# A change to a kernel

A Trainium2 kernel in raw Bass. Each change is traced through the code before it is run; then its result is given, and at the end why.

## The inputs

From the reference program:

~~~python
kernel_name = 'mk_gnn_resnorm_d2_gnn_r8_0943e0'
~~~

The reference program's inputs, by name, type and shape:

~~~text
x: float32 [12500, 64]
src: int32 [200000]
dst: int32 [200000]
edge_attr_32: float32 [200000, 32]
L0_gnn_u: float32 [1]
L0_gnn_W1f: float32 [96, 128]
L0_gnn_b1f: float32 [128]
L0_gnn_W2f: float32 [128, 64]
L0_gnn_b2f: float32 [64]
L0_gnn_W1p: float32 [96, 128]
L0_gnn_b1p: float32 [128]
L0_gnn_W2p: float32 [128, 64]
L0_gnn_b2p: float32 [64]
L0_gnn_Wc1: float32 [128, 128]
L0_gnn_bc1: float32 [128]
L0_gnn_Wc2: float32 [128, 64]
L0_gnn_bc2: float32 [64]
L1_gnn_Wl0: float32 [64, 64]
L1_gnn_bl0: float32 [64]
L1_gnn_Wr0: float32 [64, 64]
L1_gnn_Wl1: float32 [64, 64]
L1_gnn_bl1: float32 [64]
L1_gnn_Wr1: float32 [64, 64]
~~~

## The kernel

This version passes the check below. Parts that the changes do not touch are left out, as marked.

~~~python
from contextlib import ExitStack
import concourse.bass as bass
from concourse import mybir
F32 = mybir.dt.float32
I32 = mybir.dt.int32
F16 = mybir.dt.float16
BF16 = mybir.dt.bfloat16
ALU = mybir.AluOpType
ACT = mybir.ActivationFunctionType
AX_X = mybir.AxisListType.X
P = 128
N = 12500
E = 200000
D = 64
# ... lines 15 to 22 left out
W = 64
NW = N + W
BLOCKS = -(-N // P)
NP = BLOCKS * P
SBG = 15
SBS = 14
PEG = SBG * SBS
SPAN = 512
NA = N + SPAN
POOLG = 13
AHEAD = 4
INDEXED = 40
TABLE = PEG + SBS * POOLG
RANKED = PEG // 2
# ... lines 37 to 43 stand in the diff
NB = 3
ROWS = 12800
PARTS = 4
ZCOLS = ROWS * D // P // PARTS
# ... lines 48 to 56 left out
def build(nc, x, src, dst, ea, W1f, b1f, W2f, b2f, W1p, b1p, W2p, b2p, Wc1, bc1, Wc2, bc2,
          Wl0, bl0, Wr0, Wl1, bl1, Wr1, out):
    future = [nc.dram_tensor(f"future{q}", [ROWS, D], F32).ap() for q in range(TILES)]
    xT = nc.dram_tensor("xT", [D, NW], F32).ap()
    x1 = nc.dram_tensor("x1", [NP, D], F32).ap()
# ... lines 62 to 67 stand in the diff
            return ctx.enter_context(nc.sbuf_tensor(name, shape, dt))
        stage = [ExitStack()]
        def tmp(name, shape, dt=F32):
            return stage[0].enter_context(nc.sbuf_tensor(name, shape, dt))
        stage_sems = []
        def tsem(name):
            stage_sems.append(stage[0].enter_context(nc.semaphore(name)))
            return stage_sems[-1]
# ... lines 76 to 87 left out
        def sem(name):
            return ctx.enter_context(nc.semaphore(name))
        bank = [ps(f"bank{i}", [P, 512]) for i in range(8)]
# ... lines 91 to 98 stand in the diff
        ones = sb("ones", [P, D])
        window = sb("window", [P, W])
        window_i = sb("window_i", [P, W], I32)
        dump = sb("dump", [P, 1])
# ... lines 103 to 105 left out
        iota16 = sb("iota16", [P, SPAN], F16)
# ... lines 107 to 123 left out
        src_i = sb("src_i", [P, TABLE + POOLG, TILES], I32)
# ... lines 125 to 127 left out
        base_i = sb("base_i", [1, TABLE], I32)
# ... lines 129 to 132 left out
        keys = sb("keys", [P, PEG, 3, TILES], F16)
        rank16 = sb("rank16", [P, PEG, TILES], F16)
        meta = sb("meta", [P, SBS + 1, 2, BLOCKS], F16)
# ... lines 136 to 141 stand in the diff
        s_iota = sem("s_iota")
        def row(v):
            return v.rearrange("(a n) -> a n", a=1)
        def col1(v):
            return v.rearrange("(n a) -> n a", a=1)
        WEIGHTS = [
            (w1px[0:D, :], W1p[0:D, :]), (w1px[D:D + 1, :], row(b1p)), (w1fx[:, :], W1f[0:D, :]),
            (w1pe[W:W + DE, :], W1p[D:D + DE, :]), (w2f[:, :], W2f), (w2p[:, :], W2p),
            (b2frow[:, :], row(b2f).to_broadcast([P, D])), (b2pcol[:, :], col1(b2p)),
            (wc1[:, :], Wc1), (bc1col[:, :], col1(bc1)), (wc2[:, :], Wc2), (bc2col[:, :], col1(bc2)),
            (wlr[:, 0, 0:D], Wl0), (wlr[:, 0, D:2 * D], Wr0), (wlr[:, 1, 0:D], Wl1), (wlr[:, 1, D:2 * D], Wr1),
            (blrow[:, 0, :], row(bl0).to_broadcast([CP, D])), (blrow[:, 1, :], row(bl1).to_broadcast([CP, D])),
# ... lines 154 to 163 left out
        blk16 = tmp("blk16", [98, 3, GROUP], F16)
        iota_i = tmp("iota_i", [P, SPAN], I32)
# ... lines 166 to 184 left out
        (s_float, s_ext, s_rel, s_turn, s_turned, s_rowt, s_row, s_clear, s_centre, s_wt, s_wtc, s_wc,
         sA_zero, sA_t, sA_T) = [tsem(f"set{i}") for i in range(15)]
        sA_zeroed = sem("sA_zeroed")
        sA_pad = sem("sA_pad")
        s_blki = tsem("s_blki")
        s_blk16 = tsem("s_blk16")
        s_blkst = tsem("s_blkst")
        s_off = tsem("s_off")
        s_offb = tsem("s_offb")
        s_key = tsem("s_key")
        s_pad = sem("s_pad")
        s_idx = [tsem(f"s_idx{i}") for i in range(2)]
        sA_x = [tsem(f"sA_x{i}") for i in range(XPARTS)]
        sA_xT = [tsem(f"sA_xT{i}") for i in range(XPARTS)]
        with nc.Block() as block:
# ... lines 200 to 216 left out
            def _(pool):
                nc.gpsimd.memset(ident[:, :], 0.0).then_inc(s_iota, 1)
# ... lines 219 to 223 left out
                nc.gpsimd.iota(dump_i[:, :], pattern=[[0, 1]], base=N, channel_multiplier=1).then_inc(s_iota, 1)
                nc.gpsimd.iota(iota_i[:, :], pattern=[[1, SPAN]], base=1, channel_multiplier=0).then_inc(s_iota, 1)
# ... lines 226 to 234 left out
                nc.gpsimd.tensor_copy(dump[:, :], dump_i[:, :]).then_inc(s_const, 1)
                nc.gpsimd.tensor_copy(iota16[:, :], iota_i[:, :])
                def clear_table(q):
                    part = future[q].rearrange("(h p r) d -> h p (r d)", h=PARTS, p=P)
                    for h in range(PARTS):
                        pool.dma_start(part[h].rearrange("p (k n) -> p k n", k=ZREP),
                                       zero[:, :].unsqueeze(1).to_broadcast([P, ZREP, ZCOLS // ZREP])).then_inc(sA_zeroed, 16)
                pool.wait_ge(sA_zero, 1)
                pool.dma_start(xT[:, N:NW], zero[0:D, 0:W]).then_inc(sA_pad, 16)
                pool.dma_start(x1[N:NP, :], zero[0:NP - N, 0:D]).then_inc(sA_pad, 16)
                pool.dma_start(h1[N:NP, :], zero[0:NP - N, 0:D]).then_inc(sA_pad, 16)
# ... lines 246 to 257 left out
                pool.memset(cnt[:, N:NW], 0.0).then_inc(s_clear, 1)
                pool.wait_ge(sA_pad, 48)
            @block.scalar
            def _(act):
# ... lines 262 to 270 left out
                for c in range(CHUNKS):
                    act.wait_ge(sA_t, c + 1)
                    act.copy(natural(xT_all[:, c * CH:(c + 1) * CH]), slots(bank[c % 2][0:D, 0:CH])).then_inc(sA_T, 1)
            @block.tensor
            def _(pe):
# ... lines 276 to 309 left out
                pe.matmul(bank[4][:, 0:PEG], triu[0:1, :], off[:, :], start=True, stop=True).then_inc(s_offb, 1)
# ... lines 311 to 314 left out
                pe.transpose(bank[6][0:D, 2 * H:3 * H], wc2[:, :], ident[:, :]).then_inc(s_wt, 1)
# ... lines 316 to 318 left out
                pe.matmul(bank[7][0:1, D:2 * D], bc2col[:, :], centre[:, :], start=True, stop=True).then_inc(s_wc, 1)
            @block.vector
            def _(dve):
# ... lines 322 to 344 left out
                dve.tensor_tensor(centre[:, :], ident[0:D, 0:D], mean[:, :], ALU.subtract).then_inc(s_centre, 1)
# ... lines 346 to 349 left out
                for c, size in enumerate(LOADS):
                    for to in (rel, src_i):
                        dve.wait_ge(s_turn, k + 1)
                        t = bank[2 + k % 2][:, 0:TILES * size].rearrange("p (q g) -> p q g", q=TILES)
# ... lines 354 to 357 left out
                dve.memset(src_i[:, GROUPS:TABLE + POOLG, :], 0)
                dve.memset(rel[:, GROUPS:TABLE, :], -1.0e6)
                dve.memset(meta[:, :, :, :], 0.0)
                dve.memset(one16[:, :], 1.0)
                dve.memset(keep[:, :], 1.0).then_inc(s_key, 1)
# ... lines 363 to 368 stand in the diff
                dve.tensor_copy(base0[:, 0:GROUPS], bank[4][0:1, 0:GROUPS]).then_inc(s_turned, 1)
                dve.tensor_copy(spans[:, :], bank[5][0:1, 0:GROUPS]).then_inc(s_row, 1)
                dve.wait_ge(s_row, 1)
# ... lines 372 to 377 left out
                dve.tensor_scalar(rounds_i[:, :], more_i[:, :], 1, None, ALU.add).then_inc(s_row, 1)
                dve.wait_ge(s_turned, 10)
                dve.tensor_copy(base[:, :], base0[:, :])
                first = base0[:, 0:PEG].rearrange("a (s g) -> a s g", s=SBS)
                dve.tensor_tensor(off[:, :].rearrange("a (s g) -> a s g", s=SBS), first,
                                  first[:, :, 0:1].to_broadcast([1, SBS, SBG]), ALU.subtract).then_inc(s_off, 1)
# ... lines 384 to 386 left out
                dve.tensor_scalar(keys[:, :, 1, :], part_k[:, :, :], 1, None, ALU.add)
                dve.wait_ge(s_offb, 1)
                dve.tensor_tensor(drel[:, :, :], rel[:, 0:PEG, :], bank[4][:, 0:PEG].unsqueeze(2).to_broadcast([P, PEG, TILES]),
                                  ALU.add).then_inc(s_key, 1)
                dve.wait_ge(s_key, 4)
                dve.tensor_scalar(bad[:, :, :], drel[:, :, :], float(SPAN), 200.0, ALU.is_ge, ALU.mult).then_inc(s_key, 1)
                dve.tensor_scalar(keys[:, :, 2, :], drel[:, :, :], 1.0, 600.0, ALU.add, ALU.min)
                dve.wait_ge(s_key, 5)
                dve.scalar_tensor_tensor(out=keys[:, :, 0, :], in0=bad[:, :, :], scalar=1.0, in1=part_i[:, :, :],
                                         op0=ALU.add, op1=ALU.add)
                dve.wait_ge(s_wt, 1)
                dve.tensor_copy(wc2T[:, :], bank[6][0:D, 2 * H:3 * H]).then_inc(s_wtc, 1)
                turned = bank[6][0:D, 0:4 * D].rearrange("p (l a d) -> p l a d", l=2, a=2)
# ... lines 400 to 402 left out
                dve.tensor_copy(wc2c[:, :], bank[7][:, 0:D])
                dve.tensor_copy(xc[D:D + 1, :], bank[7][0:1, D:2 * D])
# ... lines 405 to 512 left out
        def windows(dve, done):
            dve.tensor_scalar(base_i[:, :], base[:, :], float(N), None, ALU.min).then_inc(done, 1)
# ... lines 515 to 520 left out
        with nc.Fori(0, rounds) as r:
            with nc.Block() as block:
                @block.sync
                def _(sp):
# ... lines 525 to 528 left out
                    def step(g, pair, b, early, ranked):
                        if ranked(0):
# ... lines 531 to 533 left out
                            sp.dma_start(blkb[:, b, :], row_g.to_broadcast([BLOCKS, GROUP])).then_inc(s_blk[b], 16)
# ... lines 535 to 537 left out
                        at = sp.value_load(base_i[0:1, g:g + 1] if isinstance(g, int)
# ... lines 539 to 542 left out
                        sp.dma_start(xwin[:, b, :], xT[:, bass.DynSlice(at, W)]).then_inc(s_win[b], 16)
                    over_groups(sp, step)
                @block.gpsimd
                def _(pool):
                    def gathers(b):
                        for q in range(TILES):
                            pool.indirect_dma_start(
                                out=gbuf[:, b, q, :], out_offset=None, in_=x[:, :],
                                in_offset=bass.IndirectOffsetOnAxis(ap=gidx[:, b, q:q + 1], axis=0)).then_inc(s_gat[b], 16)
                    def scatters(g, b):
# ... lines 553 to 560 left out
                        for q in range(TILES):
                            pool.indirect_dma_start(
                                out=future[q][:, :],
                                out_offset=bass.IndirectOffsetOnAxis(ap=sidx[:, b, q:q + 1], axis=0),
                                in_=sbuf[:, b, q, :], in_offset=None, compute_op=ALU.add).then_inc(s_sc[q], 16)
# ... lines 566 to 583 left out
                def _(dve):
# ... lines 585 to 588 left out
                    dve.memset(meta[:, :, :, :], 0.0).then_inc(s_meta, 1)
# ... lines 590 to 596 left out
                    dve.tensor_scalar(srcm[:, :, :], src_i[:, 0:GROUPS, :], dump[:, 0:1], None, ALU.subtract).then_inc(s_prep, 1)
# ... lines 598 to 600 left out
                    dve.tensor_scalar(srcm[:, :, :], srcm[:, :, :], dump[:, 0:1], None, ALU.add).then_inc(s_prep, 1)
# ... lines 602 to 604 left out
                    def add_sums(g):
                        at = dve.value_load(base_i[0:1, g:g + 1] if isinstance(g, int)
# ... lines 607 to 611 left out
                        dve.tensor_tensor(v, v, psS[:, 0:W], ALU.add).then_inc(s_acc, 1)
                        v = cnt[:, bass.DynSlice(at, W)]
                        dve.tensor_tensor(v, v, psS[0:D, W:2 * W], ALU.add).then_inc(s_acc, 1)
                    def messages(g, b):
                        dve.wait_ge(s_M, g + 1)
                        dve.tensor_tensor(msg[:, b, :, :], psM[:, 0:TILES * D].rearrange("p (q d) -> p q d", q=TILES),
                                          b2frow[:, :].unsqueeze(1).to_broadcast([P, TILES, D]),
                                          ALU.add).then_inc(s_msb, 1)
                        dve.wait_ge(s_away, g + 1)
                        dve.wait_ge(s_eu, 4 * g + 4)
                        dve.scalar_tensor_tensor(out=pick[:, b, :], in0=later[:, b, :], scalar=1.0, in1=away[:, b, :],
                                                 op0=ALU.is_equal, op1=ALU.mult).then_inc(s_pick, 1)
# ... lines 624 to 626 left out
                        dve.tensor_scalar(sidx[:, b, :], pick[:, b, :], dump[:, 0:1], None, ALU.add).then_inc(s_sidx, 1)
                    def front(g, b):
                        dve.tensor_copy(skey[:, b, :], col(srcm, g)).then_inc(s_sm, 1)
                        dve.tensor_tensor(comb[:, b, :, 0:W], window_b,
                                          col(rel, g).unsqueeze(2).to_broadcast([P, TILES, W]),
                                          ALU.is_equal).then_inc(s_oh, 1)
                        dve.wait_ge(s_sm, g + 1)
                        dve.tensor_scalar(away[:, b, :], skey[:, b, :], dump[:, 0:1], None, ALU.subtract).then_inc(s_away, 1)
                    front(0, 0)
                    def count_members(k, pair, b):
# ... lines 637 to 639 left out
                        dve.tensor_scalar(member[:, :], blkb[:, b, :], lane[0:BLOCKS, :], None, ALU.is_equal).then_inc(s_member, 1)
                        if not (isinstance(k, int) and k == 0):
                            dve.tensor_tensor(carry[:, :], count[:, GROUP - 1:GROUP],
                                              keep[0:BLOCKS, k:k + 1] if isinstance(k, int)
                                              else keep[0:BLOCKS, bass.DynSlice(k, 1)], ALU.mult).then_inc(s_carry, 1)
                            dve.wait_ge(s_carry, k)
                        dve.wait_ge(s_member, k + 1)
                        dve.tensor_tensor_scan(count[:, :], member[:, :], member[:, :], carry[:, :],
                                               ALU.add, ALU.max).then_inc(s_count, 1)
# ... lines 649 to 654 left out
                    def places(k):
                        at = slice(k, k + 1) if isinstance(k, int) else bass.DynSlice(k, 1)
# ... lines 657 to 660 left out
                        dve.tensor_copy(keyf[:, :, :], keys[:, at, :, :].rearrange("p a c q -> p (a c) q")).then_inc(s_keyf, 1)
# ... lines 662 to 665 left out
                        for q in range(TILES):
                            dve.tensor_scalar(place[:, q, :], iota16[:, 0:P], rk[:, q:q + 1], None,
                                              ALU.is_equal).then_inc(s_place, 1)
                        dve.wait_ge(s_keyf, k + 1)
                        for q in range(TILES):
                            for c in range(2):
                                dve.tensor_scalar(value[:, q, c, :], iota16[:, 0:BLOCKS], keyf[:, 0, q:q + 1],
                                                  keyf[:, c + 1, q:q + 1], ALU.is_equal, ALU.mult).then_inc(s_place, 1)
                    meta_v = meta[:, :, :, :].rearrange("p s c b -> p (s c b)")
                    def keep_places(k):
                        at = dve.value_load(sbcol[0:1, k:k + 1] if isinstance(k, int)
# ... lines 677 to 680 left out
                        dve.tensor_tensor(v, v, psK, ALU.add).then_inc(s_meta, 1)
# ... lines 682 to 715 left out
                def _(act):
                    def summed(g, b):
# ... lines 718 to 720 left out
                        act.copy(sbuf[:, b, :, :], psD[:, 0:TILES * D].rearrange("p (q d) -> p q d", q=TILES)).then_inc(s_sb, 1)
                    def step(g, pair, b, early, ranked):
# ... lines 723 to 725 left out
                        act.copy(featT[0:W + DE, b, :], psT[0:W + DE, :]).then_inc(s_stk, 1)
                        act.wait_ge(s_W, g + 1)
                        act.copy(wwin[0:W, b, :], psW).then_inc(s_wwin, 1)
                        act.wait_ge(s_X, g + 1)
                        act.copy(srcT[0:D, b, :], psX[0:D, :]).then_inc(s_srcT, 1)
# ... lines 731 to 743 left out
                def _(pe):
                    def sums(g, b, ranked):
                        if not (isinstance(g, int) and g == 0):
                            pe.wait_ge(s_acc, 2 * g)
                        if ranked(2):
                            pe.wait_ge(s_rk, g)
                        if ranked(1):
                            pe.wait_ge(s_own, g + 1)
                            v = own[:, b, :].rearrange("k (p q) -> k q p", q=TILES)
                            for q in range(TILES):
                                last = pe.matmul(psRk[:, q:q + 1], v[:, q, :], one16[0:BLOCKS, :], start=True, stop=True)
                            last.then_inc(s_RK, 1)
                        pe.wait_ge(s_hp, g + 1)
                        for q in range(TILES):
                            pe.matmul(psS[:, 0:W], hidp[:, b, q * P:(q + 1) * P], comb[:, b, q, 0:W],
                                      start=(q == 0), stop=(q == TILES - 1))
                        for q in range(TILES):
                            last = pe.matmul(psS[0:D, W:2 * W], ones[:, :], comb[:, b, q, 0:W],
                                             start=(q == 0), stop=(q == TILES - 1))
                        last.then_inc(s_S, 1)
# ... lines 764 to 843 left out
                    sums(GROUPS - 1, 0, lambda back: False)
# ... lines 845 to 854 left out
        x1_c = x1[0:N, :].rearrange("(c p q) d -> c p (q d)", p=CP, q=CQ)
        h1_c = h1[0:N, :].rearrange("(c p q) d -> c p (q d)", p=CP, q=CQ)
        out_c = out.rearrange("(c p q) d -> c p (q d)", p=CP, q=CQ)
        future_c = [f[0:N, :].rearrange("(c p q) d -> c p (q d)", p=CP, q=CQ) for f in future]
# ... lines 859 to 867 left out
        def per_node(t):
            return t.unsqueeze(2).to_broadcast([CP, CQ, D])
        fut = tmp("fut", [CP, NB, TILES, CQ * D])
        fsum, past, flow, hidc, xT_b, yc, sq, var, rows, spread_b = buffers(
            "c", ("fsum", CP, CQ * D), ("past", D, CH), ("flow", 2 * D, CH), ("hidc", H, CH), ("xTb", D + 1, CH),
            ("yc", CP, CQ * D), ("sq", CP, CQ * D), ("var", CP, CQ), ("rows", CP, CQ * D), ("spread", D, CH))
        ranked = tmp("ranked", [P, PEG, TILES])
# ... lines 875 to 881 stand in the diff
        c_xT = [tsem(f"c_xT{b}") for b in range(NB)]
        c_st = [tsem(f"c_st{b}") for b in range(NB)]
        c_inv_st = [tsem(f"c_inv_st{b}") for b in range(NB)]
        psP, psFu, psH, psO, psTr, psC = bank[0:6]
        psI = bank[6:8]
        with nc.Block() as block:
# ... lines 888 to 908 left out
            def _(pool):
                def sum_tables(c):
# ... lines 911 to 914 left out
                    pool.tensor_tensor(fsum[:, b, :], fut[:, b, 0, :], fut[:, b, 1, :], ALU.add).then_inc(c_s1, 1)
                    pool.wait_ge(c_s1, c + 1)
                    pool.tensor_tensor(fsum[:, b, :], fsum[:, b, :], fut[:, b, 2, :], ALU.add).then_inc(c_s2, 1)
                    pool.wait_ge(c_s2, c + 1)
                    pool.tensor_tensor(fsum[:, b, :], fsum[:, b, :], fut[:, b, 3, :], ALU.add).then_inc(c_sum, 1)
# ... lines 920 to 925 left out
            def _(dve):
                dve.memset(xT_b[D:D + 1, :, :], 1.0).then_inc(c_ones, 1)
                dve.tensor_single_scalar(ranked[:, :, :], rank16[:, :, :], float(P), ALU.is_le).then_inc(c_left, 1)
# ... lines 929 to 931 left out
                dve.tensor_scalar(rel[:, 0:PEG, :], rel[:, 0:PEG, :], float(W), None, ALU.add).then_inc(c_left, 1)
                dve.wait_ge(c_left, 3)
                dve.scalar_tensor_tensor(out=rel[:, 0:PEG, :], in0=placed[:, :, :], scalar=-1.0e6, in1=rel[:, 0:PEG, :],
                                         op0=ALU.mult, op1=ALU.add).then_inc(c_left, 1)
                dve.wait_ge(c_left, 4)
                dve.tensor_reduce(most[:, :], rel[:, :, :].rearrange("p g q -> p (g q)"), AX_X, ALU.max).then_inc(c_left, 1)
                def leftover():
# ... lines 939 to 941 left out
                    dve.tensor_single_scalar(mostrow[:, 1:2], mostrow[:, 0:1], float(W), ALU.is_ge).then_inc(c_left, 1)
                    dve.tensor_scalar(mostrow[:, 2:3], rounds_i[:, :], -1.0, None, ALU.add).then_inc(c_left, 1)
# ... lines 944 to 948 left out
                def past_side(c):
# ... lines 950 to 953 left out
                    dve.scalar_tensor_tensor(out=past[:, b, :], in0=chunk(cnt, c), scalar=b2pcol[:, 0:1],
                                             in1=psP[0:D, 0:CH], op0=ALU.mult, op1=ALU.add).then_inc(c_past, 1)
# ... lines 956 to 972 left out
                def variance(c):
# ... lines 974 to 977 left out
                    dve.tensor_reduce(var[:, b, :], by_slot(sq[:, b, :]), AX_X, ALU.add).then_inc(c_var, 1)
# ... lines 979 to 986 left out
                    dve.tensor_tensor(by_slot(rows[:, b, :]), by_slot(yc[:, b, :]), per_node(var[:, b, :]),
                                      ALU.mult).then_inc(c_rows, 1)
                stages(None, past_side, past_mean, leaky, None, variance, normal)
# ... lines 990 to 995 stand in the diff
                    act.wait_ge(c_F, c + 1)
                    act.copy(natural(flow[D:2 * D, c % NB, :]), slots(psFu[0:D, 0:CH])).then_inc(c_fT, 1)
                def hidden(c):
# ... lines 999 to 1002 left out
                def centred(c):
# ... lines 1004 to 1009 left out
                    act.copy(yc[:, b, :], psO[0:CP, 0:CQ * D]).then_inc(c_yc, 1)
# ... lines 1011 to 1014 left out
                def turned(c):
                    act.wait_ge(c_T, c + 1)
                    act.copy(natural(chunk(acc[D:2 * D, :], c)), slots(psTr[0:D, 0:CH])).then_inc(c_x1T, 1)
                def keep_inverse(c):
# ... lines 1019 to 1022 left out
                    if c >= NB:
                        act.wait_ge(*stored(c_inv_st, c))
                    act.copy(natural(spread_b[:, c % NB, :]), slots(psI[c % 2][0:D, 0:CH])).then_inc(c_spread, 1)
                def spread(c):
# ... lines 1027 to 1035 stand in the diff
                    pe.matmul(psP[0:D, 0:CH], w2p[:, :], chunk(acc, c), start=True, stop=True).then_inc(c_P, 1)
                    if c >= 1:
                        pe.wait_ge(c_max, c)
                    v = natural(chunk(cnt[0:1, :], c))
                    for q in range(CQ):
                        last = pe.transpose(psC[0:CP, q:q + 1], v[:, q, :], ident[0:1, 0:1])
                    last.then_inc(c_C, 1)
                def spread_inverse(c):
# ... lines 1044 to 1046 left out
                    for q in range(CQ):
                        last = pe.transpose(psI[c % 2][0:D, q * CP:(q + 1) * CP], inv[:, c, q:q + 1].to_broadcast([CP, D]),
                                            ident[0:CP, 0:CP])
# ... lines 1050 to 1053 left out
                    for q in range(CQ):
                        last = pe.transpose(psFu[0:D, q * CP:(q + 1) * CP], fsum[:, c % NB, q * D:(q + 1) * D],
                                            ident[0:CP, 0:CP])
# ... lines 1057 to 1074 left out
                def turn_back(c):
# ... lines 1076 to 1078 left out
                    for q in range(CQ):
                        last = pe.transpose(psTr[0:D, q * CP:(q + 1) * CP], rows[:, c % NB, q * D:(q + 1) * D],
                                            ident[0:CP, 0:CP])
# ... lines 1082 to 1084 left out
                pe.wait_ge(c_yc, CHUNKS)
                pe.transpose(psO[0:1, 0:P], most[:, 0:1], ident[:, :]).then_inc(c_mostT, 1)
        next_stage()
# ... lines 1088 to 1094 stand in the diff
            at = same.index(m)
            return same[at - 1] - (POOLG if at == 0 else 0)
        ADDS = POOLG + 3
        for layer in range(2):
            oneh = tmp(f"oneh{layer}", [P, 4, TILES, W])
# ... lines 1100 to 1109 stand in the diff
            edge_sems.clear()
            def lsem(name):
                return esem(L + name)
            t_gat = [sem(f"{L}gat{m}") for m in range(POOLG)]
            t_ggat = [sem(f"{L}ggat{q}") for q in range(TILES)]
            t_prep = lsem("prep")
            t_nidx = lsem("nidx")
            t_open = lsem("open")
            t_open2 = lsem("open2")
            t_one = lsem("one")
            t_S = lsem("S")
            t_acc = lsem("acc")
            t_xf = [lsem(f"xf{b}") for b in range(3)]
            t_hi = lsem("hi")
            t_rest = lsem("rest")
            t_mid = lsem("mid")
            t_x = lsem("x")
            t_metaf = lsem("metaf")
# ... lines 1128 to 1148 stand in the diff
                        for m in range(POOLG):
                            if m == 0:
                                pool.wait_ge(t_nidx, i + 1)
                            pool.wait_ge(t_S, POOLG * i + (m + 1))
                            for q in range(TILES):
                                pool.wait_ge(t_at, BLOCKS * i + max((TILES * m + q) * BLOCKS // (TILES * POOLG) - AHEAD, 0) + 1)
                                pool.sem_inc(t_open, 1)
                                pool.indirect_dma_start(
                                    out=gb1[:, m, q, :], out_offset=None, in_=frm[:, :],
                                    in_offset=bass.IndirectOffsetOnAxis(ap=nidx[:, i % 2, m, q:q + 1], axis=0)).then_inc(t_gat[m], 16)
                @block.vector
                def _(dve):
                    def indices(i):
                        dve.tensor_copy(nidx[:, i % 2, :, :], src_i[:, POOLG * i + PEG:POOLG * i + PEG + POOLG, :]).then_inc(t_nidx, 1)
                    dve.sem_inc(t_acc, ADDS)
                    indices(0)
                    dve.tensor_copy(window[:, :], window_i[:, :]).then_inc(t_prep, 1)
                    dve.tensor_copy(base[:, :], base0[:, :]).then_inc(t_prep, 1)
# ... lines 1167 to 1173 stand in the diff
                        dve.tensor_tensor(xf[:, c % 3, :, :], xf[:, c % 3, :, :], pieces[:, own_b, 0:D],
                                          ALU.subtract).then_inc(t_rest, 1)
                        dve.wait_ge(t_mid, c + 1)
# ... lines 1177 to 1191 stand in the diff
                        dve.tensor_tensor(oneh[:, ONE_SLOT[m], :, :], window_b,
                                          rel[:, POOLG * i + PEG + m, :].unsqueeze(2).to_broadcast([P, TILES, W]),
                                          ALU.is_equal).then_inc(t_one, 1)
                    def add_window(at, ps_v, width, i, n):
                        dve.wait_ge(t_acc, ADDS * i + (n + ADDS))
                        v = acc[0:D, bass.DynSlice(at, width)]
                        dve.tensor_tensor(v, v, ps_v, ALU.add).then_inc(t_acc, 1)
# ... lines 1199 to 1232 stand in the diff
                    for c in range(BLOCKS // XB):
                        own_b = slice(c * XB, (c + 1) * XB)
                        act.wait_ge(t_xf[c % 3], 16 * (c // 3 + 1))
# ... lines 1236 to 1267 stand in the diff
                        k = before(SUM_SLOT, m)
                        pe.wait_ge(t_acc, ADDS * i + ((k + 1 + ADDS) if k >= 0 else (k + POOLG + 1)))
# ... lines 1270 to 1288 stand in the diff
                    @block.gpsimd
                    def _(pool):
                        with pool.Fori(0, length) as g:
                            pool.wait_ge(t_nidx, g + 1)
                            pool.sem_inc(t_open, 1)
                            for q in range(TILES):
                                pool.indirect_dma_start(
                                    out=gb1[:, 0, q, :], out_offset=None, in_=frm[:, :],
                                    in_offset=bass.IndirectOffsetOnAxis(ap=nidx[:, 0, 0, q:q + 1], axis=0)).then_inc(t_ggat[q], 16)
                    @block.vector
                    def _(dve):
                        dve.sem_inc(t_acc, 1)
                        dve.tensor_scalar(window[:, :], window[:, :], float(W), None, ALU.add).then_inc(t_prep, 1)
                        dve.tensor_scalar(base[:, :], base[:, :], float(W), None, ALU.add).then_inc(t_prep, 1)
                        dve.wait_ge(t_prep, 2)
                        dve.tensor_scalar(base_i[:, :], base[:, :], float(N), None, ALU.min).then_inc(t_prep, 1)
                        dve.wait_ge(t_prep, 3)
                        with dve.Fori(0, length) as g:
                            dve.tensor_copy(nidx[:, 0, 0, :], src_i[:, bass.DynSlice(g, 1), :].rearrange(
                                "p a q -> p (a q)")).then_inc(t_nidx, 1)
                            dve.tensor_tensor(oneh[:, 0, :, :], window_b,
                                              rel[:, bass.DynSlice(g, 1), :].rearrange(
                                                  "p a q -> p (a q)").unsqueeze(2).to_broadcast([P, TILES, W]),
                                              ALU.is_equal).then_inc(t_one, 1)
                            at = dve.value_load(base_i[0:1, bass.DynSlice(g, 1)], min_val=0, max_val=N)
# ... lines 1314 to 1320 stand in the diff
                            pe.wait_ge(t_one, g + 1)
                            pe.wait_ge(t_acc, g + 1)
                            for q in range(TILES):
# ... lines 1324 to 1330 stand in the diff
            next_stage()
            h_b, hsq, norm, rows = buffers(
                L, ("h", CP, CQ * D), ("hsq", CP, CQ * D), ("norm", CP, CQ), ("rows", CP, CQ * D))
            if layer == 1:
# ... lines 1335 to 1337 left out
            (u_scaled, u_A, u_h, u_hsq, u_n, u_max, u_inv, u_rows, u_T, u_hT, u_y, u_tot, u_mean, u_yc,
             u_ysq, u_sd, u_rs, u_last) = [tsem(f"{L}u{i}") for i in range(18)]
            u_res = [tsem(f"{L}res{b}") for b in range(NB)]
            u_st = [tsem(f"{L}st{b}") for b in range(NB)]
            u_inv_ld = [tsem(f"{L}inv{b}") for b in range(NB)]
            inv_b, = buffers(L + "i", ("inv", D, CH))
            psA = bank[0:2]
            psTr = bank[2:4]
            with nc.Block() as block:
                @block.sync
                def _(sp):
# ... lines 1349 to 1362 left out
                    if layer == 0:
# ... lines 1364 to 1379 left out
                if layer == 1:
                    @block.gpsimd
                    def _(pool):
# ... lines 1383 to 1386 left out
                        def residual(c):
# ... lines 1388 to 1392 left out
                            pool.tensor_tensor(y[:, b, :], rows[:, b, :], res[:, b, :], ALU.add).then_inc(u_y, 1)
# ... lines 1394 to 1403 left out
                def _(dve):
                    def combine(c):
# ... lines 1406 to 1409 left out
                        dve.tensor_tensor(by_slot(h_b[:, b, :]), by_slot(psA[c % 2][0:CP, 0:CQ * D]),
                                          blrow[:, layer, :].unsqueeze(1).to_broadcast([CP, CQ, D]),
                                          ALU.add).then_inc(u_h, 1)
# ... lines 1413 to 1426 left out
                    def mean_y(c):
# ... lines 1428 to 1431 left out
                        dve.tensor_reduce(tot[:, b, :], by_slot(y[:, b, :]), AX_X, ALU.add).then_inc(u_tot, 1)
# ... lines 1433 to 1449 left out
                def _(act):
# ... lines 1451 to 1460 left out
                    def turned(c):
                        act.wait_ge(u_T, c + 1)
                        act.copy(natural(chunk(acc[D:2 * D, :], c)), slots(psTr[c % 2][0:D, 0:CH])).then_inc(u_hT, 1)
# ... lines 1464 to 1522 left out
~~~

## The check

Each version is built for the chip and then run in the instruction-level simulator with its race detector on. The run must end, and the outputs must be finite and agree with the reference within bounds. A version can fail by a data race, a semaphore race, a deadlock, NaN or inf, wrong values, a read of memory that it has not written, or a refusal by the build. The simulator fills memory that was never written with NaN and refuses most reads of bytes that still belong to an earlier tile. The race detector takes semaphore waits and drains, with what follows from them, as order. Queue order serves between TensorE's matmuls and transposes, except in the row-tile case below; on another engine it does not order a compute instruction's write after an earlier compute instruction's read, whatever the distance. It also counts as data races, when nothing orders them, two engines on one PSUM bank and 32-partition quadrant, reads included; two matmuls from different row tiles of one tiling mode into one bank and quadrant; and two Pool instructions in which different Q7 cores both read or both write the same 16 partitions, the cores being counted from each operand's start partition. A wait on an engine's compute instruction covers its earlier compute instructions. Most reads of SBUF or PSUM bytes last written under another tensor's name are refused, padding included.

## Change 1, to the kernel above

~~~diff
--- before.py
+++ after.py
@@ -37,7 +37,13 @@
 XB = 7
 XPCS = 3
 RING = 7
-AR = 3
+AR = 2
+LEAD = 8
+DR = 14
+PW = XPCS * 64
+STEPS = SBS * BLOCKS
+CHUNKED = STEPS // RING
+MID = 4
 CH = 500
 CP, CQ = 125, 4
 CHUNKS = N // CH
@@ -62,6 +68,7 @@
     h1 = nc.dram_tensor("h1", [NP, D], F32).ap()
     invT = nc.dram_tensor("invT", [D, N], F32).ap()
     blkrow = nc.dram_tensor("blkrow", [PEG, GROUP], F16).ap()
+    lanes = nc.dram_tensor("lanes", [SBS, BLOCKS, P], F16).ap()
     ctx = ExitStack()
     with ctx:
         def sb(name, shape, dt=F32):
@@ -91,8 +98,8 @@
         acc = sb("acc", [P, NA])
         wide = sb("wide", [P, NW])
         cnt = wide[0:D, :]
-        parts16 = wide[:, 0:(BLOCKS * XPCS + 1) * D // 2].bitcast(BF16)
-        pieces = parts16[:, 0:BLOCKS * XPCS * D].rearrange("p (b k) -> p b k", b=BLOCKS)
+        parts16 = wide[:, 0:BLOCKS * XPCS * D // 2].bitcast(BF16)
+        pieces = parts16.rearrange("p (b k) -> p b k", b=BLOCKS)
         ident = sb("ident", [P, P])
         mean = sb("mean", [D, D])
         triu = sb("triu", [P, P])
@@ -136,6 +143,8 @@
         sbcol = sb("sbcol", [1, PEG], I32)
         keep = sb("keep", [P, PEG])
         lane = sb("lane", [P, 1])
+        lane1 = sb("lane1", [P, 1])
+        ident16 = sb("ident16", [P, P], F16)
         one16 = sb("one16", [P, 1], F16)
         s_const = sem("s_const")
         s_weights = sem("s_weights")
@@ -363,6 +372,8 @@
                 dve.wait_ge(s_key, 1)
                 dve.memset(keep[:, :].rearrange("p (s g) -> p s g", s=SBS)[:, :, 0:1], 0.0)
                 dve.tensor_scalar(lane[:, :], dump[:, :], -float(N), None, ALU.add)
+                dve.tensor_scalar(lane1[:, :], dump[:, :], 1.0 - float(N), None, ALU.add)
+                dve.tensor_copy(ident16[:, :], ident[:, :])
                 dve.memset(rel[0:OVERLAP // TILES, GROUPS - 1, :], -1.0e6).then_inc(s_turned, 1)
                 dve.wait_ge(s_rowt, 1)
                 dve.memset(base0[:, GROUPS:TABLE], 0.0)
@@ -875,7 +886,9 @@
         placed = tmp("placed", [P, PEG, TILES])
         most = tmp("most", [P, 1])
         mostrow = tmp("mostrow", [1, 4])
+        lane16 = tmp("lane16", [BLOCKS, SBS, P], F16)
         (c_left, c_mostT) = [tsem(f"c_left{i}") for i in range(2)]
+        (c_turned, c_lane, c_lane_st) = [tsem(f"c_lane{i}") for i in range(3)]
         (c_ones, c_s1, c_s2, c_sum, c_P, c_C, c_past, c_max, c_inv, c_I, c_flow, c_F, c_fT, c_H, c_hb, c_hc, c_O, c_yc,
          c_sq, c_var, c_sd, c_rs, c_rows, c_T, c_x1T, c_spread) = [tsem(f"c_{i}") for i in range(26)]
         c_fut = [tsem(f"c_fut{b}") for b in range(NB)]
@@ -990,6 +1003,13 @@
                 leftover()
             @block.scalar
             def _(act):
+                act.wait_ge(c_turned, 1)
+                for k in range(4):
+                    n = min(4, SBS - 4 * k)
+                    act.copy(lane16[:, 4 * k:4 * k + n, :],
+                             bank[1 + k][0:BLOCKS, 0:n * P].rearrange("b (s p) -> b s p", s=n)).then_inc(c_lane, 1)
+                act.wait_ge(c_lane, 4)
+                act.dma_start(lanes.rearrange("s b p -> b s p"), lane16[:, :, :]).then_inc(c_lane_st, 16)
                 def future_side(c):
                     if c >= NB:
                         act.wait_ge(c_H, c - NB + 1)
@@ -1027,9 +1047,15 @@
                     hidden(c)
                     keep_inverse(c)
                 stages(None, None, future_side, spread, centred, deviation, None, turned)
+                act.wait_ge(c_lane_st, 16)
             @block.tensor
             def _(pe):
+                for i in range(SBS):
+                    last = pe.matmul(bank[1 + i // 4][0:BLOCKS, (i % 4) * P:(i % 4 + 1) * P], meta[:, i, 0, :],
+                                     ident16[:, :], start=True, stop=True)
+                last.then_inc(c_turned, 1)
                 pe.wait_ge(c_ones, 1)
+                pe.wait_ge(c_lane, 4)
                 def past_side(c):
                     if c >= 1:
                         pe.wait_ge(c_past, c)
@@ -1088,7 +1114,7 @@
         passes = nc.values_load(passes_i[0:1, 0:1], min_val=1, max_val=N // W + 1)
         length = nc.values_load(length_i[0:1, 0:1], min_val=1, max_val=GROUPS)
         ONE_SLOT = [0, 1, 2, 3] * 3 + [2]
-        SUM_SLOT = [0, 1, 2] * 4 + [1]
+        SUM_SLOT = [0, 1] * 6 + [0]
         TAKE = [15 * m // 2 + 5 for m in range(POOLG)]
         def before(slots_, m):
             same = [k for k in range(POOLG) if slots_[k] == slots_[m]]
@@ -1100,10 +1126,11 @@
             gb1 = tmp(f"gb{layer}", [P, POOLG, TILES, D])
             nidx = tmp(f"nidx{layer}", [P, 2, POOLG, TILES], I32)
             xf = tmp(f"xf{layer}", [P, 3, XB, D])
+            laneb = tmp(f"laneb{layer}", [P, 3, RING, P], F16)
             at_src = tmp(f"at_src{layer}", [P, 2, RING, P], BF16)
-            at_dst = tmp(f"at_dst{layer}", [P, RING, SPAN], BF16)
-            dense = tmp(f"dense{layer}", [P, AR, SPAN], BF16)
-            metaf = tmp(f"metaf{layer}", [P, 2, BLOCKS])
+            at_dst = tmp(f"at_dst{layer}", [P, DR, SPAN], BF16)
+            rows16 = tmp(f"rows16{layer}", [P, AR, 2, 4 * D], BF16)
+            metaf = tmp(f"metaf{layer}", [P, BLOCKS])
             midsum = tmp(f"midsum{layer}", [D, SPAN])
             frm = (x1, h1)[layer]
             L = f"L{layer}_"
@@ -1128,21 +1155,35 @@
             t_at = lsem("at")
             t_A = lsem("A")
             t_cp = lsem("cp")
-            t_end = lsem("end")
+            t_pad = lsem("pad")
+            t_src = lsem("src")
+            t_ln = [lsem(f"ln{b}") for b in range(3)]
             t_ap = lsem("ap")
             t_ms = lsem("ms")
             psA = bank[0:AR]
-            psHM = bank[3]
-            psL = bank[4]
-            psG = bank[5:8]
+            psHM = bank[2:4]
+            psL = bank[4:6]
+            def psG(slot):
+                return bank[6 + slot][0:D, 0:W]
             blocks_of = frm.rearrange("(b p) d -> p b d", p=P)
+            def lane_rows(k):
+                row_k = lanes[k // (BLOCKS // RING), (k % (BLOCKS // RING)) * RING:(k % (BLOCKS // RING) + 1) * RING, :]
+                return row_k.rearrange("b p -> (b p)").rearrange("(a n) -> a n", a=1).to_broadcast([P, RING * P])
             with nc.Block() as block:
                 @block.sync
                 def _(sp):
+                    def load_lanes(k):
+                        if k >= 3:
+                            sp.wait_ge(t_src, k - 2)
+                        sp.dma_start(laneb[:, k % 3, :, :].rearrange("p r n -> p (r n)"), lane_rows(k)).then_inc(t_ln[k % 3], 16)
                     for c in range(BLOCKS // XB):
                         if c >= 3:
                             sp.wait_ge(t_x, c - 2)
                         sp.dma_start(xf[:, c % 3, :, :], blocks_of[:, c * XB:(c + 1) * XB, :]).then_inc(t_xf[c % 3], 16)
+                        if c < 3:
+                            load_lanes(c)
+                    for k in range(3, CHUNKED):
+                        load_lanes(k)
                 @block.gpsimd
                 def _(pool):
                     for i in range(SBS):
@@ -1167,7 +1208,7 @@
                     dve.tensor_scalar(base_i[:, :], base0[:, :], float(N), None, ALU.min).then_inc(t_prep, 1)
                     dve.wait_ge(t_prep, 3)
                     dve.tensor_scalar(base[:, 0:PEG], base0[:, 0:PEG], -float(W), None, ALU.add)
-                    dve.memset(parts16[:, BLOCKS * XPCS * D:(BLOCKS * XPCS + 1) * D], 0.0).then_inc(t_end, 1)
+                    dve.memset(rows16[:, :, :, PW:4 * D], 0.0).then_inc(t_pad, 1)
                     for c in range(BLOCKS // XB):
                         own_b = slice(c * XB, (c + 1) * XB)
                         dve.wait_ge(t_hi, c + 1)
@@ -1177,15 +1218,21 @@
                         dve.tensor_tensor(pieces[:, own_b, 2 * D:3 * D], xf[:, c % 3, :, :], pieces[:, own_b, D:2 * D],
                                           ALU.subtract).then_inc(t_x, 1)
                     def sources(k):
-                        dve.tensor_tensor(at_src[:, k % 2, :, :], iota16[:, 0:P].unsqueeze(1).to_broadcast([P, RING, P]),
-                                          metaf[:, 0, k * RING:(k + 1) * RING].unsqueeze(2).to_broadcast([P, RING, P]),
-                                          ALU.is_equal)
-                    def destinations(b):
-                        dve.tensor_scalar(at_dst[:, b % RING, :], iota16[:, :], metaf[:, 1, b:b + 1], None,
+                        dve.wait_ge(t_ln[k % 3], 16 * (k // 3 + 1))
+                        if k >= 2:
+                            dve.wait_ge(t_A, RING * (k - 1))
+                        dve.tensor_scalar(at_src[:, k % 2, :, :], laneb[:, k % 3, :, :], lane1[:, 0:1], None,
+                                          ALU.is_equal).then_inc(t_src, 1)
+                    def destinations(t):
+                        if t >= DR:
+                            dve.wait_ge(t_ap, t - DR + 1)
+                        b = t % BLOCKS
+                        dve.tensor_scalar(at_dst[:, t % DR, :], iota16[:, :], metaf[:, b:b + 1], None,
                                           ALU.is_equal).then_inc(t_at, 1)
                     def places_of(i):
-                        dve.tensor_copy(metaf[:, :, :], meta[:, i, :, :] if isinstance(i, int) else
-                                        meta[:, bass.DynSlice(i, 1), :, :].rearrange("p a c b -> p (a c) b")).then_inc(t_metaf, 1)
+                        if i >= 1:
+                            dve.wait_ge(t_at, BLOCKS * i)
+                        dve.tensor_copy(metaf[:, :], meta[:, i, 1, :]).then_inc(t_metaf, 1)
                         dve.wait_ge(t_metaf, i + 1)
                     def compare(i, m):
                         dve.wait_ge(t_S, POOLG * i + (before(ONE_SLOT, m) + 1 + POOLG))
@@ -1199,34 +1246,38 @@
                     def add_sums(i, m):
                         at = dve.value_load(base_i[0:1, POOLG * i + PEG + m:POOLG * i + PEG + m + 1], min_val=0, max_val=N)
                         dve.wait_ge(t_S, POOLG * i + (m + 1 + POOLG))
-                        add_window(at, psG[SUM_SLOT[m]][0:D, 0:W], W, i, m)
+                        add_window(at, psG(SUM_SLOT[m]), W, i, m)
+                    def add_dense(i):
+                        at = dve.value_load(base_i[0:1, SBG * i:SBG * i + 1], min_val=0, max_val=N)
+                        dve.wait_ge(t_ap, BLOCKS * i + BLOCKS)
+                        add_window(at, psL[i % 2][0:D, :], SPAN, i, POOLG)
+                        add_window(at, psHM[i % 2][0:D, :], SPAN, i, POOLG + 1)
+                        dve.wait_ge(t_ms, i + 2)
+                        add_window(at, midsum[:, :], SPAN, i, POOLG + 2)
                     places_of(0)
                     sources(0)
-                    for b in range(RING):
-                        destinations(b)
+                    for t in range(LEAD):
+                        destinations(t)
                     for i in range(SBS):
                         for b in range(BLOCKS):
+                            t = BLOCKS * i + b
                             for m in range(POOLG):
                                 if b == TAKE[m] - 5:
                                     compare(i, m)
-                            dve.wait_ge(t_A, BLOCKS * i + (b + 1))
-                            if b == BLOCKS - RING:
-                                dve.wait_ge(t_at, BLOCKS * i + BLOCKS)
+                            if t % RING == 0 and t // RING + 1 < CHUNKED:
+                                sources(t // RING + 1)
+                            if b + LEAD == BLOCKS and i + 1 < SBS:
                                 places_of(i + 1)
-                            if b % RING == 0:
-                                sources((b // RING + 1) % (BLOCKS // RING))
-                            destinations((b + RING) % BLOCKS)
+                            if t + LEAD < STEPS:
+                                destinations(t + LEAD)
+                            if b == MID and i >= 1:
+                                add_dense(i - 1)
                             for m in range(POOLG):
                                 if b == TAKE[m] + 2:
                                     add_sums(i, m)
                             if b == INDEXED and i < SBS - 1:
                                 indices(i + 1)
-                        at = dve.value_load(base_i[0:1, SBG * i:SBG * i + 1], min_val=0, max_val=N)
-                        dve.wait_ge(t_ap, BLOCKS * i + BLOCKS)
-                        add_window(at, psL[0:D, :], SPAN, i, POOLG)
-                        add_window(at, psHM[0:D, :], SPAN, i, POOLG + 1)
-                        dve.wait_ge(t_ms, i + 2)
-                        add_window(at, midsum[:, :], SPAN, i, POOLG + 2)
+                    add_dense(SBS - 1)
                 @block.scalar
                 def _(act):
                     act.sem_inc(t_ms, 1)
@@ -1236,32 +1287,45 @@
                         act.copy(pieces[:, own_b, 0:D], xf[:, c % 3, :, :]).then_inc(t_hi, 1)
                         act.wait_ge(t_rest, c + 1)
                         act.copy(pieces[:, own_b, D:2 * D], xf[:, c % 3, :, :]).then_inc(t_mid, 1)
-                    for i in range(SBS):
-                        for b in range(BLOCKS):
-                            act.wait_ge(t_A, BLOCKS * i + (b + 1))
-                            act.copy(dense[:, b % AR, :], psA[b % AR][:, :]).then_inc(t_cp, 1)
+                    def middle(i):
                         act.wait_ge(t_acc, ADDS * i + ADDS)
                         act.wait_ge(t_ap, BLOCKS * i + BLOCKS)
-                        act.copy(midsum[:, :], psHM[D:2 * D, :]).then_inc(t_ms, 1)
+                        act.copy(midsum[:, :], psHM[i % 2][D:2 * D, :]).then_inc(t_ms, 1)
+                    for j in range(STEPS // 2):
+                        act.wait_ge(t_A, 2 * j + 2)
+                        act.copy(rows16[:, j % AR, :, 0:PW],
+                                 psA[j % AR][:, 0:2 * PW].rearrange("p (h k) -> p h k", h=2)).then_inc(t_cp, 1)
+                        if j % (BLOCKS // 2) == 2 and j > 2:
+                            middle(j // (BLOCKS // 2) - 1)
+                    middle(SBS - 1)
                 @block.tensor
                 def _(pe):
                     pe.sem_inc(t_S, POOLG)
-                    def adjacency(i, b):
-                        pe.wait_ge(t_at, BLOCKS * i + (b + 1))
-                        pe.matmul(psA[b % AR][:, :], at_src[:, (b // RING) % 2, b % RING, :], at_dst[:, b % RING, :],
-                                  start=True, stop=True).then_inc(t_A, 1)
-                    def apply(i, b):
-                        pe.wait_ge(t_cp, BLOCKS * i + (b + 1))
-                        if b == 0:
-                            pe.wait_ge(t_acc, ADDS * i + (ADDS - 1))
-                            pe.wait_ge(t_ms, i + 1)
-                        if b == 0:
-                            pe.wait_ge(t_x, 1)
-                            pe.wait_ge(t_end, 1)
-                        if b % XB == XB - 1 and b < BLOCKS - 1:
-                            pe.wait_ge(t_x, b // XB + 2)
-                        pe.matmul(psHM[:, :], pieces[:, b, 0:2 * D], dense[:, b % AR, :], start=(b == 0), stop=(b == BLOCKS - 1))
-                        pe.matmul(psL[:, :], parts16[:, (b * XPCS + 2) * D:(b * XPCS + 4) * D], dense[:, b % AR, :],
+                    def rows_of(t):
+                        b = t % BLOCKS
+                        j = t // 2
+                        if t % RING == 0:
+                            pe.wait_ge(t_src, t // RING + 1)
+                        if t < BLOCKS and b % XB == 0:
+                            pe.wait_ge(t_x, b // XB + 1)
+                        if t % 2 == 0 and j >= AR:
+                            pe.wait_ge(t_cp, j - AR + 1)
+                        pe.matmul(psA[j % AR][:, (t % 2) * PW:(t % 2 + 1) * PW], at_src[:, (t // RING) % 2, t % RING, :],
+                                  pieces[:, b, :], start=True, stop=True).then_inc(t_A, 1)
+                    def apply(t):
+                        i, b = t // BLOCKS, t % BLOCKS
+                        j = t // 2
+                        if t % 2 == 0:
+                            pe.wait_ge(t_cp, j + 1)
+                        if t == 0:
+                            pe.wait_ge(t_pad, 1)
+                        pe.wait_ge(t_at, t + 1)
+                        if b == 0 and i >= 2:
+                            pe.wait_ge(t_acc, ADDS * (i - 1) + ADDS - 1)
+                            pe.wait_ge(t_ms, i)
+                        pe.matmul(psHM[i % 2][:, :], rows16[:, j % AR, t % 2, 0:2 * D], at_dst[:, t % DR, :],
+                                  start=(b == 0), stop=(b == BLOCKS - 1))
+                        pe.matmul(psL[i % 2][:, :], rows16[:, j % AR, t % 2, 2 * D:4 * D], at_dst[:, t % DR, :],
                                   start=(b == 0), stop=(b == BLOCKS - 1)).then_inc(t_ap, 1)
                     def sums(i, m):
                         pe.wait_ge(t_one, POOLG * i + (m + 1))
@@ -1270,19 +1334,19 @@
                         pe.wait_ge(t_gat[m], 64 * i + 64)
                         pe.sem_inc(t_open2, 1)
                         for q in range(TILES):
-                            last = pe.matmul(psG[SUM_SLOT[m]][0:D, 0:W], gb1[:, m, q, :], oneh[:, ONE_SLOT[m], q, :],
+                            last = pe.matmul(psG(SUM_SLOT[m]), gb1[:, m, q, :], oneh[:, ONE_SLOT[m], q, :],
                                              start=(q == 0), stop=(q == TILES - 1))
                         last.then_inc(t_S, 1)
-                    for i in range(SBS):
-                        for b in range(BLOCKS):
-                            adjacency(i, b)
-                            if b >= 2:
-                                apply(i, b - 2)
-                            for m in range(POOLG):
-                                if b == TAKE[m]:
-                                    sums(i, m)
-                        apply(i, BLOCKS - 2)
-                        apply(i, BLOCKS - 1)
+                    for j in range(STEPS // 2 + 1):
+                        if j < STEPS // 2:
+                            rows_of(2 * j)
+                            rows_of(2 * j + 1)
+                        if j >= 1:
+                            for t in (2 * j - 2, 2 * j - 1):
+                                apply(t)
+                                for m in range(POOLG):
+                                    if t % BLOCKS == TAKE[m]:
+                                        sums(t // BLOCKS, m)
             clear(edge_sems)
             with nc.Fori(0, passes) as r:
                 with nc.Block() as block:
@@ -1314,7 +1378,7 @@
                             dve.wait_ge(t_acc, g + 1)
                             dve.wait_ge(t_S, g + 1)
                             v = acc[0:D, bass.DynSlice(at, W)]
-                            dve.tensor_tensor(v, v, psG[0][0:D, 0:W], ALU.add).then_inc(t_acc, 1)
+                            dve.tensor_tensor(v, v, psG(0), ALU.add).then_inc(t_acc, 1)
                     @block.tensor
                     def _(pe):
                         with pe.Fori(0, length) as g:
@@ -1324,7 +1388,7 @@
                                 pe.wait_ge(t_ggat[q], r * (16 * GROUPS) + (16 * g + 16))
                             pe.sem_inc(t_open, 1)
                             for q in range(TILES):
-                                last = pe.matmul(psG[0][0:D, 0:W], gb1[:, 0, q, :], oneh[:, 0, q, :],
+                                last = pe.matmul(psG(0), gb1[:, 0, q, :], oneh[:, 0, q, :],
                                                  start=(q == 0), stop=(q == TILES - 1))
                             last.then_inc(t_S, 1)
                 clear(edge_sems)
~~~

### Trace

**Step 1. The hunks in order.**
- Constants: AR 3→2, LEAD=8, DR=14, PW=192, STEPS=14·98=1372, CHUNKED=196, MID=4.
- A DRAM tensor `lanes` [14, 98, 128] F16 appears. `parts16` loses its extra zero block, and `lane1` and `ident16` are added and filled by VectorE in the set-up.
- Node stage: `lane16`, three semaphores, 14 matmuls into banks 1–4, four ScalarE copies, a DMA to `lanes`.
- SUM_SLOT goes to two slots. `laneb`, a 14-deep `at_dst`, `rows16` and a halved `metaf` come in; `dense` goes. `t_end` goes; `t_pad`, `t_src` and `t_ln` come.
- PSUM: psA banks 0–1, psHM 2–3, psL 4–5, psG 6–7.
- SP loads lane rows. VectorE, ScalarE and TensorE loops are rewritten so that rows are selected first and scattered second. The later passes use `psG(0)`.

**Step 2. Is the algebra still the same?** `lanes[i,b,m]` is `meta[m,i,0,b]`, by `meta[:, i, 0, :]` against `ident16`. `at_src[n,m]` is 1 where that value equals `lane1[n]` = n+1, since dump is N+n and `1.0 - float(N)` is added. `keys[:, :, 1, :]` holds `part_k + 1`, and `iota16` starts at 1, so the old and new comparisons agree; a value of 0 selects nothing. `rows_of` gives [128 slots, 192] and `apply` gives rows16.T @ at_dst. That is the old product associated the other way. Each selected row is one bf16 piece or zero, so the bf16 copy is exact. In psL, columns 192:256 of the weights are the memset zeros, and only rows 0:D are read. Values hold.

**Step 3. Node stage.** Groups n = 4, 4, 4, 2 sit in banks 1..4, at most 512 columns each, on 98 partitions. Several `start=True` matmuls share a bank, but none accumulates, and the PSUM page says the flag clears bits and not data. ScalarE waits `c_turned` 1, set on the 14th matmul, which covers the earlier ones. TensorE waits `c_lane` 4 before anything else touches banks 1–4. The DMA waits `c_lane` 4, and its completion of 16 is awaited at the end of ScalarE's stream, inside the block. `ident16` is copied after `centre` has already read `ident`; the wait itself stands in left-out lines. `lane1` reads `dump`, exactly as `lane` does beside it.

**Step 4. Lane rows.** `load_lanes(k)` waits `t_src` k−2, which is sources(k−3), the last reader of slot k%3. k=3 needs 1, k=195 needs 193. `sources(k)` waits 16·(k//3+1); loads k and k+3 on one semaphore are never in flight together, because the later waits on the earlier's reader. In DRAM, k=195 reads superblock 13, blocks 91..97: in bounds. On SP, the loads from k=3 on follow the x loads, which need `t_x`; VectorE finishes all 14 chunks before sources(0), so no cycle forms here.

**Step 5. at_src.** sources(k) overwrites slot k%2 after `t_A` ≥ 7(k−1), the end of chunk k−2. k=2, at t=7, waits 7. TensorE waits `t_src` at each t%7==0, odd t included. For t=1365 it waits 196, which sources(195) supplies at t=1358.

**Step 6. psA and rows16.** Can ScalarE overwrite rows16[j%2] while apply of pair j−2 still reads it? Its only wait is `t_A` 2j+2. TensorE issues apply(2j−4) and apply(2j−3) in iteration j−1, before rows_of(2j+1) in iteration j. The TensorE page has matmuls complete in program order, so the count covers them. For j=2: t_A 6 follows apply(0), apply(1). psA reuse: pair 2 waits `t_cp` 1, the copy of pair 0. Both halves end at column 384, inside a bank. Padding and copies touch disjoint columns, and `t_pad` precedes apply(0).

**Step 7. at_dst and metaf.** destinations(t) waits `t_ap` t−13, so apply(t−14) is done; t=14 waits 1. apply(t) waits `t_at` t+1. At b=90, `places_of(i+1)` waits 98(i+1), exactly the destinations issued by then (through t+7), and the next, t+8, is the first block of i+1. metaf is overwritten after its last reader and awaited through `t_metaf`.

**Step 8. Accumulation order.** Per superblock VectorE adds 13 sums (b=7..97), then the dense three at b=4 of the next one, before its first sum. That gives 16 per superblock on an initial 16, matching `ADDS * i + (n + ADDS)`. apply(98i), i≥2, waits 16(i−1)+15: for i=2, 31 = 16 + 13 + psL + psHM of superblock 0, the banks' previous user. `t_ms` ≥ i covers middle(i−2). `middle(i)` waits 16i+16, so midsum's last reader is done. ScalarE calls it at j=51 with 0, at j=639 with 12, and finally with 13. VectorE takes partitions 0–63 of psHM and ScalarE 64–127: different quadrants.

**Step 9. psG on two slots.** m=0: k=12−13=−1, wait 16i+13, the add of sum 12 of i−1. m=1: k=−2, wait 16i+12. m=2: 16i+17, the add of m=0. All match the previous user of the slot.

**Step 10. Is there a cycle?** VectorE at step t needs at most apply(t−6), or rows_of(t−1) at a chunk start; those need destinations to about t−3 and a chunk already built. At t=98i+4, `add_dense(i-1)` needs middle(i−1), thus copy j=49i+2, thus rows_of(98i+5). Before that TensorE runs apply(98i+1), whose destination exists (issued to 98i+12), and chunk 14i was built at 98i−7. sums(i,0), at 98i+5, comes later on the queue. add_sums at TAKE+2 needs rows_of(TAKE+3) at most, already fed. compare comes five steps before its sum. Gathers wait at most for `t_at` 98i+93 and earlier `t_S`, ahead of need. Nothing closes a loop.

**Step 11. Legality and space.** Operands are f16 with f16, or bf16 with bf16, at most 512 columns. PSUM inputs are one per VectorE instruction, and `metaf` and `lane1` scalars are fp32. Every TensorE read of `pieces` follows `t_x`, chunk by chunk during the first superblock. A layer grows by 7168 + 5376 + 2048 − 3072 − 392 = 11128 bytes; the node stage grows by 3584. The totals rest on left-out allocations and cannot be formed.

**Step 12. Forecast.** No race, cycle or wrong index was found. The riskiest new access is ScalarE's write of rows16 without a wait on `t_ap`. It is closed by `act.wait_ge(t_A, 2 * j + 2)` together with TensorE's order. What remains open is SBUF space and hidden lines. The version is expected to pass.

Verdict before the run: it passes the check (chance of passing: 84 in 100).

### Result

The version passed the check. It also gave the right result on a Trainium2 chip.

## Why change 1 passed

A near version failed with a data race:

~~~text
PsumBankConflict: PSUM bank conflict (core 0): PE WRITE(bank7) and the earlier DVE READ(bank7) both use PSUM bank 7, partitions 0-31, and nothing orders them: the earlier instruction is DVE instruction #10404 and engine PE is only synchronized with DVE instructions through #10402.
Prior Instruction I-10296 : DVE TensorTensor out=[dt.float32@acc_set:R[DVE_tmp_10299][[13012, 64], [1, 64]]] in=[dt.float32@acc_set:R[DVE_tmp_10299][[13012, 64], [1, 64]], dt.float32@bank7_set:[[512, 64], [1, 64]]] op=AluOpType.add  update:S[L0_acc]++1
[cut]
~~~

From that version to this one:

~~~diff
--- before.py
+++ after.py
@@ -38,5 +38,5 @@
 XPCS = 3
 RING = 7
-AR = 3
+AR = 2
 LEAD = 8
 DR = 14
@@ -1115,5 +1115,5 @@
         length = nc.values_load(length_i[0:1, 0:1], min_val=1, max_val=GROUPS)
         ONE_SLOT = [0, 1, 2, 3] * 3 + [2]
-        SUM_SLOT = [0, 1, 2] * 4 + [1]
+        SUM_SLOT = [0, 1] * 6 + [0]
         TAKE = [15 * m // 2 + 5 for m in range(POOLG)]
         def before(slots_, m):
@@ -1162,8 +1162,8 @@
             t_ms = lsem("ms")
             psA = bank[0:AR]
-            psHM = bank[3:5]
-            psL = bank[5:7]
+            psHM = bank[2:4]
+            psL = bank[4:6]
             def psG(slot):
-                return bank[7][0:D, slot * W:(slot + 1) * W]
+                return bank[6 + slot][0:D, 0:W]
             blocks_of = frm.rearrange("(b p) d -> p b d", p=P)
             def lane_rows(k):
~~~

The place most easily broken is the index sums' PSUM, now squeezed to two slots. `return bank[6 + slot][0:D, 0:W]` gives each slot a whole bank. `SUM_SLOT = [0, 1] * 6 + [0]` uses only those two slots, so the previous user of a slot is the previous user of its bank, and `pe.wait_ge(t_acc, ADDS * i + ((k + 1 + ADDS) if k >= 0 else (k + POOLG + 1)))` waits for that user's add: 16i+13 for m=0 (sum 12 before), 16i+12 for m=1 (sum 11), 16i+17 for m=2 (sum 0).

The near version had the same wait, but `return bank[7][0:D, slot * W:(slot + 1) * W]` put three slots in one bank. The wait covered only the last add in the same slot, two to four sums back. Adds of the neighbouring slots could still be reading bank 7. The message says so: a PE write and a VectorE add on bank 7, partitions 0-31, PE ordered only through #10402 against #10404. The 64 by 64 read and `L0_acc` fit a window add; which sum wrote is not named, likely the next one.

The rule is in the PSUM page and the message: guard by bank and quadrant, not by address. `AR = 2` freed the bank that lets psG have two.

The trace in hindsight. The forecast was right. Step 9 decided it: recounted, 16i+13, 16i+12 and 16i+17 are the adds of the previous users. It argued by slot and left the one-slot-per-bank fact to step 1's "psG 6–7", so it did not say why the bank matters. Step 12 named rows16 as the riskiest access, while the near run broke in psG. Steps 3 and 11 rested partly on left-out lines: the wait that makes `ident` ready before `centre` and `ident16` read it, and the SBUF total. The pass settles that the space sufficed and that this schedule ended; the chip run also gave the right result.

To carry over. When PSUM slots are packed or moved, check that the wait before each matmul covers every reader of the whole bank and quadrant, not only the reader of the same columns.
